# Cross-attention block followed by a top-2 mixture-of-experts feed-forward layer

A Trainium2 kernel in raw Bass, and a series of changes to it. Each change is traced through the code, then its result is given.

The kernel walks through slots of eight per pair of 128-row blocks: each slot handles one head pair of the attention, and later slots also carry expert blocks, gathers and the final combine. The tensor queue computes queries, keys, scores, products and transposes into PSUM. Scalar does exponentials and the high halves of float32r splits, Vector does maxima, sums, low halves, residuals and routing, and Pool does the normalisation of probabilities, scatters and gathers. Vector keeps each pair's routing results, Pool scatters normalised rows to `sorted_x`, expert blocks are loaded by the sync queue, and Pool gathers the results back into `got`. Order between engines comes from counted semaphores, and the general tensor jobs share three PSUM banks by their place in the plan's order.

## The inputs

The reference program's inputs, by name, type and shape:

~~~text
x: float32 [64, 128, 256]
ctx_768: float32 [64, 128, 192]
L0_xattn_Wq: float32 [256, 1024]
L0_xattn_Wkv: float32 [192, 2048]
L0_xattn_Wproj: float32 [1024, 256]
L0_xattn_bproj: float32 [256]
L0_ffn_gate_w: float32 [8, 256]
L0_ffn_expert_w: float32 [8, 256, 256]
L0_ffn_expert_b: float32 [8, 256]
L0_ffn_combine_w: float32 [256, 256]
~~~

## The kernel

This version passes the check below. Parts that the changes do not touch are left out, as marked.

~~~python
from contextlib import ExitStack
import concourse.bass as bass
from concourse import mybir
P = 128
F32 = mybir.dt.float32
F32R = mybir.dt.float32r
U32 = mybir.dt.uint32
I32 = mybir.dt.int32
ALU = mybir.AluOpType
ACT = mybir.ActivationFunctionType
AX_X = mybir.AxisListType.X
HALF = 64
HEAD_PAIRS = 8
SLOTS = HEAD_PAIRS
EPS = 1e-5
ROUND = 8388608.0
CHUNKS = (8, 8, 7, 6, 3)
RING = 3
BANKS = 3
ATTENTION_JOBS = {
    1: [("value", 2, 0)],
    2: [("value", 3, 0)],
# ... lines 23 to 28 left out
KINDS = ("value", "turn_x", "turn_x1", "gate", "rank", "turn_block", "expert", "turn_mixed", "combine")
def per(kind):
    return 4 if kind == "value" else 1
def wait(eng, sem, count):
    if count > 0:
        eng.wait_ge(sem, count)
class Plan:
    def __init__(self, pairs):
# ... lines 37 to 43 left out
        for c, end in enumerate(self.ends):
            at = max(at, SLOTS * (end + 1) + 6)
            for b in range(self.blocks[c]):
                self.turn[at] = (c, b, self.first[c] + b)
                at += 1
            free = max(free, at + 4)
            for m in range(end - CHUNKS[c], end):
                if m >= 2:
                    free = max(free, sorted(self.mix)[m - 2] + 1)
                for k in range(4):
                    while len(self.gather.get(free, [])) >= self.room(free, pairs):
                        free += 1
                    self.gather.setdefault(free, []).append((m, k))
                self.mix[max(free + 2, max(self.mix, default=0) + 2)] = m
                free += 1
# ... lines 59 to 74 left out
            self.jobs_at[s, "early"], self.jobs_at[s, "mid"], self.jobs_at[s, "late"] = early, mid, late
            order += early + mid + late
        self.place = {job: n for n, job in enumerate(order)}
        self.order = order
    def room(self, s, pairs):
        i, u = s // SLOTS, s % SLOTS
        if i < pairs:
            return 0 if u < 4 else 1
        return 4 if i > pairs + 1 else 2
    def bank(self, kind, k):
        return self.place[kind, k] % BANKS
    def before_in_bank(self, kind, k):
        n = self.place[kind, k] - BANKS
        return self.order[n] if n >= 0 else None
def xattn_moe_kernel(nc, x, ctxT, wq, wkv, wkv_rest, wproj, bproj, gateT, expertT, expert_b, combineT, out):
    pairs = x.shape[0] // (2 * P)
    C = x.shape[1]
    D = wq.shape[1]
    E = gateT.shape[1]
    N2 = 2 * P
    plan = Plan(pairs)
    REGION = x.shape[0] + P * (len(CHUNKS) + 1)
    REGIONS = E + 1
    ROWS = REGIONS * REGION
    x_pairs = x.rearrange("(j t p) c -> j p t c", t=2, p=P)
    out_pairs = out.rearrange("(j t p) c -> j p t c", t=2, p=P)
    x1_kept = nc.dram_tensor("x1_kept", [pairs * 2 * P, C], F32, kind="Internal").ap()
    x1_pairs = x1_kept.rearrange("(j t p) c -> j p t c", t=2, p=P)
    sorted_x = nc.dram_tensor("sorted_x", [ROWS, C], F32, kind="Internal").ap()
    sorted_y = [nc.dram_tensor(f"sorted_y{c}", [n * P, C], F32, kind="Internal").ap() for c, n in enumerate(plan.blocks)]
    expert_table = nc.dram_tensor("expert_table", [REGIONS * P, 4 * C], F32, kind="Internal").ap()
    bias_table = nc.dram_tensor("bias_table", [(REGIONS + 1) * 2, C], F32, kind="Internal").ap()
    with ExitStack() as stack:
        def sb(name, shape, dt=F32):
            return stack.enter_context(nc.sbuf_tensor(name, shape, dt))
        def sem(name):
            return stack.enter_context(nc.semaphore(name))
        def hilo(name, shape):
            return [sb(name + "_hi", shape, F32R), sb(name + "_lo", shape, F32R)]
# ... lines 114 to 153 left out
        taken = [0]
        def carve(n, rows):
            at = taken[0]
            taken[0] = at + rows * n
            assert taken[0] <= 8 * D
            piece = flat_stage[:, at:at + rows * n]
            return piece if rows == 1 else piece.rearrange("p (r n) -> p r n", r=rows)
        got = [carve(C, 4) for _ in range(2)]
        x1_back = [carve(2 * C, 1) for _ in range(2)]
        x_block = [carve(C, 1) for _ in range(RING)]
        y_block = [carve(C, 1) for _ in range(RING)]
        th = [carve(C, 1) for _ in range(2)]
        taken[0] = 6 * D
        o_full = carve(P, 2)
        xb = carve(C, 2)
        chosen = carve(E, 4 * max(CHUNKS))
        shifts = carve(E, 4 * max(CHUNKS))
        y_row = carve(4 * max(CHUNKS), 1)
        stats = [sb(f"stats{n}", [P, 2, 6]) for n in (1, 2)]
# ... lines 173 to 206 left out
        qk_ps = stack.enter_context(nc.psum_tensor("qk_ps", [P, 512], F32))
        s_ps = stack.enter_context(nc.psum_tensor("s_ps", [P, 512], F32))
        pT_ps = stack.enter_context(nc.psum_tensor("pT_ps", [P, 512], F32))
        o_ps = stack.enter_context(nc.psum_tensor("o_ps", [P, 512], F32))
        proj_ps = stack.enter_context(nc.psum_tensor("proj_ps", [P, 512], F32))
        gen_ps = [stack.enter_context(nc.psum_tensor(f"gen_ps{b}", [P, 512], F32)) for b in range(BANKS)]
# ... lines 213 to 243 left out
        o_hi, o_lo, xn_done, xn2_done = (sem(n) for n in ("o_hi", "o_lo", "xn_done", "xn2_done"))
        bn_done = [sem(f"bn_done{n}") for n in (1, 2)]
        mv_done = [sem(f"mv_done{n}") for n in (1, 2)]
        top_done, route_step, top_w_done, hot_done, rows_done, blocks_done = (
            sem(n) for n in ("top_done", "route_step", "top_w_done", "hot_done", "rows_done", "blocks_done"))
        ctx_rest = sem("ctx_rest")
        ctx_lo, probs_done, weighted = (
            sem(n) for n in ("ctx_lo", "probs_done", "weighted"))
        eps_done = [sem(f"eps_done{n}") for n in (1, 2)]
        rstd_done = [sem(f"rstd_done{n}") for n in (1, 2)]
        block = stack.enter_context(nc.Block())
        def exists(j):
            return 0 <= j < pairs
        def slots():
            for s in range(-SLOTS, plan.last + 1):
                yield s, s // SLOTS, s % SLOTS
        def blocks_in_ring(r, n):
            return (n - r + RING - 1) // RING
        WEIGHTS = [
# ... lines 263 to 271 left out
        SPLIT = [
# ... lines 273 to 280 left out
        BY_VECTOR, EXPERTS_FROM, COMBINE_SPLIT = 3, 4, len(SPLIT) - 1
        QSCALE = float(HALF) ** -0.5
        @block.sync
        def _(sp):
            def load_x(j):
                wait(sp, made["turn_x"], j)
                sp.dma_start(x_raw[:, :, :], x_pairs[j]).then_inc(x_in, 16)
            def load_ctx(j):
                wait(sp, ctx_hi, j)
                wait(sp, ctx_lo, j)
                wait(sp, ctx_rest, j)
                sp.dma_start(c_raw[:, :, :], ctxT[j].rearrange("p (a n) -> p a n", a=2)).then_inc(c_in, 16)
            def spread_keys(j, p):
                n = j * HEAD_PAIRS + p
                sp.wait_ge(qk_lo, n + 1)
                wait(sp, s_made, n - 1)
                if n < 2:
                    sp.wait_ge(zeroed, 2)
                for h in range(2):
                    rows = slice(h * HALF, (h + 1) * HALF)
                    sp.dma_start(k_s[p % 2][rows, :, h, :].bitcast(F32),
                                 qk_s[p % 2][rows, :, N2:].bitcast(F32)).then_inc(k_in[p % 2], 16)
            def clear_after(c):
                sp.wait_ge(clear_ready, c + 1)
# ... lines 305 to 329 left out
            def load_block(c, b, n):
# ... lines 331 to 341 left out
                if n == 0:
                    sp.wait_ge(bias_stored, 96)
                    sp.wait_ge(dump_cleared, 16)
                wait(sp, made["turn_block"], n - RING + 1)
                row = sp.value_load(blocks[b:b + 1, c, 0:1], min_val=0, max_val=ROWS - P)
                sp.dma_start(x_block[r], sorted_x[bass.ds(row, P), :]).then_inc(x_block_in[r], 16)
                wait(sp, made["expert"], n - RING + 1)
                e = sp.value_load(blocks[b:b + 1, c, 1:2], min_val=0, max_val=E)
                sp.dma_start(w_block[r][:, :, :].bitcast(F32).rearrange("p a n -> p (a n)"),
# ... lines 351 to 353 left out
            def store_block(c, b, n):
                sp.wait_ge(drained["expert"], n + 1)
                sp.dma_start(sorted_y[c][b * P:(b + 1) * P, :], y_block[n % RING]).then_inc(y_stored[n % RING], 16)
# ... lines 357 to 362 left out
            sp.dma_start(bias_raw[E:E + 1, :], bproj.rearrange("(e c) -> e c", c=C)).then_inc(ebias_in, 16)
            for n in range(4, 7):
                load_weights(n)
            load_ctx(1)
            load_x(1)
            for s, i, u in slots():
                if exists(i) and u + 1 < SLOTS:
                    spread_keys(i, u + 1)
                if exists(i + 1) and u + 1 == SLOTS:
                    spread_keys(i + 1, 0)
                if u == 3 and exists(i):
                    wait(sp, x1_done, i)
                    if i == 0:
                        sp.wait_ge(w_lo_pool, 1)
                    sp.dma_start(xb, x_pairs[i]).then_inc(xres_in, 16)
                if u == 3 and exists(i - 1):
                    sp.wait_ge(x1_done, i)
                    sp.dma_start(x1_pairs[i - 1], x1[:, :, :]).then_inc(x1_saved, 16)
                if u == 5 and i >= 0 and exists(i + 2):
                    load_ctx(i + 2)
                    load_x(i + 2)
                if i == 0:
                    if u == 0:
                        keep_bias()
                    keep_expert(u)
                if i == 1 and u == 0:
                    sp.wait_ge(zero_ready, 1)
                    sp.dma_start(sorted_x[E * REGION:E * REGION + max(plan.blocks) * P, :].rearrange("(b p) c -> p b c", p=P),
                                 zero_rows[:, :].unsqueeze(1).broadcast_to([P, max(plan.blocks), C])).then_inc(dump_cleared, 16)
                if u == 0 and i - 1 in plan.ends:
                    clear_after(plan.ends.index(i - 1))
# ... lines 394 to 408 left out
            for b in range(2):
                sp.wait_ge(out_stored[b], 16 * (pairs // 2))
        @block.tensor
        def _(pe):
            def products(out_ap, terms, start=True, stop=True, skip=False):
                for n, (l, r) in enumerate(terms):
                    mm = pe.matmul(out_ap, l, r, start=start and n == 0, stop=stop and n == len(terms) - 1,
                                   skip_group_check=skip)
                return mm
            def three(lhs, rhs, pick_l, pick_r):
                return [(pick_l(lhs[a]), pick_r(rhs[b])) for a, b in ((0, 0), (0, 1), (1, 0))]
            def queries_keys(j, p):
# ... lines 421 to 435 left out
                ]).then_inc(qk_made, 1)
            def scores(j, p):
                pe.wait_ge(k_in[p % 2], 32 * ((j * HEAD_PAIRS + p) // 2 + 1))
                wait(pe, exp_done, j * HEAD_PAIRS + p)
                for t in range(2):
                    mm = products(s_ps[:, t * N2:(t + 1) * N2].rearrange("p (h n) -> p h n", h=2), three(
                        (0, 1), (0, 1), lambda part: qk_s[p % 2][:, part, t * P:(t + 1) * P],
                        lambda part: k_s[p % 2][:, part, :, t * P:(t + 1) * P]))
                mm.then_inc(s_made, 1)
            def turn_probs(j, p):
                pe.wait_ge(probs_done, j * HEAD_PAIRS + p + 1)
                wait(pe, pT_lo, j * HEAD_PAIRS + p)
                for k in range(4):
                    mm = pe.transpose(pT_ps[:, k * P:(k + 1) * P], probs[p % 2][:, k, :], ident[:, :])
                mm.then_inc(pT_made, 1)
            def attend(j, p):
                pe.wait_ge(pT_lo, j * HEAD_PAIRS + p + 1)
                if p % 4 == 0:
                    pe.wait_ge(drained["value"], 4 * j + 2 * (p // 4) + 2)
                wait(pe, o_out, j * HEAD_PAIRS + p)
                for t in range(2):
                    mm = products(o_ps[:, t * N2:(t + 1) * N2], three(
                        v_s, pT_s, lambda v: v[:, t, p * P:(p + 1) * P], lambda q: q[:, t * N2:(t + 1) * N2]))
                mm.then_inc(o_made, 1)
            def project(j, p):
                pe.wait_ge(o_lo, j * HEAD_PAIRS + p + 1)
                if p == 0:
                    wait(pe, x1_done, j)
                    if j == 0:
                        pe.wait_ge(w_lo_pool, 1)
                if j == 0 and p == HEAD_PAIRS - 1:
                    pe.wait_ge(bias_in, 16)
                    pe.wait_ge(const_r, 2)
                for t in range(2):
                    terms = three(o_s[p % 2], wproj_s, lambda o: o[:, t, :], lambda w: w[:, p, :])
                    if p == HEAD_PAIRS - 1:
                        terms.append((ones_s[:, :], pbias[:, :]))
                    mm = products(proj_ps[:, t * C:(t + 1) * C], terms,
                        start=p == 0 and t == 0, stop=p == HEAD_PAIRS - 1, skip=True)
                mm.then_inc(proj_made, 1)
            def value(n, bank):
                j, c, t = n // 4, n % 4 // 2, n % 2
                pe.wait_ge(ctx_lo, j + 1)
                pe.wait_ge(ctx_rest, j + 1)
                if n == 0:
# ... lines 481 to 483 left out
                rows = slice(t * P, (t + 1) * P)
                cols = slice(D + c * 512, D + (c + 1) * 512)
                return products(bank[:, :], [
                    (hi[:, 0, rows], wkv0_s[0][:, cols]), (lo[:, rows], wkv0_s[0][:, cols]),
                    (hi[:, 0, rows], wkv0_s[1][:, cols]),
                    (hi[:, 1, rows], wkvr_s[0][:, cols]), (hi[:, 1, rows], wkvr_s[1][:, cols])])
            def turn_sum(src, bank):
                for t in range(2):
                    for a in range(2):
                        for k in range(2):
                            mm = pe.matmul(bank[:, a * N2 + t * P:a * N2 + (t + 1) * P],
                                           src[:, 2 * t + k, a * P:(a + 1) * P], ident[:, :], is_transpose=True,
                                           start=k == 0, stop=k == 1)
                return mm
            def turn(src, bank):
                for t in range(2):
                    for a in range(2):
                        mm = pe.transpose(bank[:, a * N2 + t * P:a * N2 + (t + 1) * P],
                                          src[:, t, a * P:(a + 1) * P], ident[:, :])
                return mm
# ... lines 504 to 524 left out
            def expert(n, bank):
                pe.wait_ge(drained["turn_block"], n + 1)
                pe.wait_ge(w_block_in[n % RING], 16 * (n // RING + 1))
                pe.wait_ge(b_block_in[n % RING], 16 * (n // RING + 1))
                xs, w = xbT[n % 2], w_block[n % RING]
                terms = []
                for a in range(2):
                    terms += three(xs, (w[:, a, :], w[:, 2 + a, :]), lambda y: y[:, a, :], lambda part: part)
                terms.append((ones_s[:, :], b_block[n % RING][:, :]))
                return products(bank[:, 0:C], terms)
            def combine(m, bank):
                pe.wait_ge(drained["turn_mixed"], m + 1)
                if m == 0:
                    pe.wait_ge(w_lo_pool, COMBINE_SPLIT - BY_VECTOR + 1)
                for t in range(2):
                    terms = []
                    for a in range(2):
                        terms += three(mT_s, wcomb_s, lambda y: y[:, a, t * P:(t + 1) * P], lambda w: w[:, a, :])
                    mm = products(bank[:, t * C:(t + 1) * C], terms)
                return mm
            def general(s, position):
                for kind, n in plan.jobs_at[s, position]:
                    if (before := plan.before_in_bank(kind, n)) is not None:
                        pe.wait_ge(drained[before[0]], before[1] + 1)
                    bank = gen_ps[plan.bank(kind, n)]
                    if kind == "value":
                        mm = value(n, bank)
                    elif kind == "turn_x":
                        pe.wait_ge(xn_done, n + 1)
                        mm = turn(x_raw, bank)
                    elif kind == "turn_x1":
                        pe.wait_ge(xn2_done, n + 1)
                        mm = turn(xn2[n % 2], bank)
                    elif kind == "gate":
                        mm = gate(n, bank)
                    elif kind == "rank":
                        mm = rank(n, bank)
                    elif kind == "turn_block":
                        mm = turn_block(n, bank)
                    elif kind == "expert":
                        mm = expert(n, bank)
                    elif kind == "turn_mixed":
                        pe.wait_ge(weighted, n + 1)
                        mm = turn_sum(got[n % 2], bank)
                    else:
                        mm = combine(n, bank)
                    mm.then_inc(made[kind], 1)
            pe.wait_ge(const_b, 2)
            for s, i, u in slots():
                now, before, nxt = exists(i), exists(i - 1), exists(i + 1)
                if u == 0 and before:
                    turn_probs(i - 1, 7)
                if u > 0 and now:
                    turn_probs(i, u - 1)
                general(s, "early")
                if u < 6 and now:
                    queries_keys(i, u + 2)
                if u >= 6 and nxt:
                    queries_keys(i + 1, u - 6)
                general(s, "mid")
                if u < 2 and before:
                    project(i - 1, 6 + u)
                if u >= 2 and now:
                    project(i, u - 2)
                if u < 7 and now:
                    scores(i, u + 1)
                if u == 7 and nxt:
                    scores(i + 1, 0)
                if u == 0 and before:
                    attend(i - 1, 7)
                if u > 0 and now:
                    attend(i, u - 1)
                general(s, "late")
        @block.scalar
        def _(act):
            def split_hi(sem_in, count, pieces, done):
                act.wait_ge(sem_in, count)
                for to, of in pieces:
                    last = act.copy(to, of)
                last.then_inc(done, 1)
            def weight_hi(n):
                raw, hi, _ = SPLIT[n]
# ... lines 607 to 613 left out
                else:
                    act.wait_ge(w_in[6], 16)
                act.activation(hi, raw, ACT.Copy, scale=QSCALE if n == 0 else 1.0).then_inc(w_hi, 1)
            def keys_values_ctx(j):
                act.wait_ge(c_in, (j + 1) * 16)
                wait(act, made["value"], 4 * (j - 2) + 4)
                wait(act, qk_made, (j - 2) * HEAD_PAIRS + 8)
                act.copy(cT[j % 2][0][:, :, :], c_raw[:, :, :]).then_inc(ctx_hi, 1)
            def exps(j, p):
                n = j * HEAD_PAIRS + p
                act.wait_ge(max_done, n + 1)
                wait(act, pT_made, n - 1)
                for k in range(4):
                    last = act.activation(probs[p % 2][:, k, :], s_ps[:, k * P:(k + 1) * P], ACT.Exp,
                                          bias=neg_max[p % 2][:, k:k + 1])
                last.then_inc(exp_done, 1)
            def qk(j, p):
                n = j * HEAD_PAIRS + p
                wait(act, s_made, n - 1)
                split_hi(qk_made, n + 1, [(qk_s[p % 2][:, 0, :], qk_ps[:, :])], qk_hi)
            def pT(j, p):
                n = j * HEAD_PAIRS + p
                wait(act, o_made, n)
                split_hi(pT_made, n + 1, [(pT_s[0][:, :], pT_ps[:, :])], pT_hi)
            def attended(j, p):
                n = j * HEAD_PAIRS + p
                wait(act, o_lo, n)
                if n == 0:
                    act.wait_ge(w_lo_pool, 1)
                bank = o_ps[:, :].rearrange("p (t n) -> p t n", t=2)
                split_hi(o_made, n + 1, [(o_full[0:HALF, :, :], bank[0:HALF, :, 0:P]),
                                         (o_full[HALF:P, :, :], bank[HALF:P, :, P:N2])], o_out)
            def tanh(n):
                act.wait_ge(made["expert"], n + 1)
                wait(act, drained["expert"], n - 1)
                bank = gen_ps[plan.bank("expert", n)]
                act.activation(th[n % 2], bank[:, 0:C], ACT.Tanh, scale=0.5).then_inc(tanh_done, 1)
            def general(s, position):
                for kind, n in plan.jobs_at[s, position]:
                    bank = gen_ps[plan.bank(kind, n)]
                    if kind == "value":
                        j, c, t = n // 4, n % 4 // 2, n % 2
                        wait(act, o_made, j * HEAD_PAIRS + 4 * c - 4)
                        split_hi(made[kind], n + 1, [(v_s[0][:, t, c * 512:(c + 1) * 512], bank[:, :])], hi_of[kind])
                    elif kind == "turn_x":
                        wait(act, qk_made, (n - 2) * HEAD_PAIRS + 8)
                        to = xT[n % 2][0][:, :, :].rearrange("p a n -> p (a n)")
                        split_hi(made[kind], n + 1, [(to, bank[:, :])], hi_of[kind])
                    elif kind == "turn_x1":
                        wait(act, made["gate"], n)
                        to = x1T[0][:, :, :].rearrange("p a n -> p (a n)")
                        split_hi(made[kind], n + 1, [(to, bank[:, :])], hi_of[kind])
                    elif kind == "turn_block":
                        wait(act, made["expert"], n - 1)
                        to = xbT[n % 2][0][:, :, :].rearrange("p a n -> p (a n)")
                        split_hi(made[kind], n + 1, [(to, bank[:, 0:N2])], hi_of[kind])
                    elif kind == "turn_mixed":
                        wait(act, made["combine"], n)
                        to = mT_s[0][:, :, :].rearrange("p a n -> p (a n)")
                        split_hi(made[kind], n + 1, [(to, bank[:, :])], hi_of[kind])
            def weigh(m):
                act.wait_ge(gathered[m % 2], 64 * (m // 2 + 1))
                act.wait_ge(top_w_done, m + 1)
                for k in range(4):
                    last = act.activation(got[m % 2][:, k, :], got[m % 2][:, k, :], ACT.Copy, scale=top_w[:, m, k:k + 1])
                last.then_inc(weighted, 1)
            def gate_exps(j):
                act.wait_ge(top_done, j + 1)
                for t in range(2):
                    last = act.activation(gate_exp[:, t, :], top8[:, t, :], ACT.Exp,
                                          bias=neg_top[:, t:t + 1], accum_out=gate_sum[:, t:t + 1])
                last.then_inc(gate_exp_done, 1)
            act.wait_ge(zeroed, 2)
            act.activation(neg_top[:, :], minus_half[:, :], ACT.Exp)
            act.wait_ge(const_b, 3)
            act.copy(before_s[:, :], before_f).then_inc(const_r, 1)
            for s, i, u in slots():
                now, before, nxt = exists(i), exists(i - 1), exists(i + 1)
                if now:
                    exps(i, u)
                if u == 0 and before:
                    pT(i - 1, 7)
                if u > 0 and now:
                    pT(i, u - 1)
                if s - 2 in plan.turn:
                    tanh(plan.turn[s - 2][2])
                general(s, "early")
                if u < 6 and now:
                    qk(i, u + 2)
                if u >= 6 and nxt:
                    qk(i + 1, u - 6)
                if u == 7 and before:
                    gate_exps(i - 1)
                if u == 3 and nxt:
                    keys_values_ctx(i + 1)
                general(s, "mid")
                if s in plan.mix:
                    weigh(plan.mix[s])
                if u == 0 and before:
                    attended(i - 1, 7)
                if u > 0 and now:
                    attended(i, u - 1)
                if i == -1 and u == 4:
                    for n in range(BY_VECTOR + 1):
# ... lines 718 to 727 left out
        def _(dve):
            def split_lo(hi_sem, count, pieces, done):
                dve.wait_ge(hi_sem, count)
                for lo, of, hi in pieces:
                    last = dve.tensor_tensor(lo, of, hi.bitcast(F32), ALU.subtract)
                last.then_inc(done, 1)
            def weight_lo(n):
                dve.wait_ge(w_hi, n + 1)
                raw, hi, lo = SPLIT[n]
                if n == 0:
                    dve.scalar_tensor_tensor(out=lo, in0=raw, scalar=QSCALE, in1=hi.bitcast(F32),
                                             op0=ALU.mult, op1=ALU.subtract).then_inc(w_lo_dve, 1)
                else:
                    rows = HALF if n == 2 else P
                    dve.tensor_tensor(lo[0:rows, :], raw[0:rows, :], hi[0:rows, :].bitcast(F32),
                                      ALU.subtract).then_inc(w_lo_dve, 1)
            def norm_stats(n, src):
                for t in range(2):
                    dve.bn_stats(stats[n][:, t, :], src[:, t, :]).then_inc(bn_done[n], 1)
            def stats_ready(j, n):
                dve.wait_ge(bn_done[n], 2 * j + 2)
                wait(dve, (xn_done, xn2_done)[n], j)
            def norm_merge(n):
                for t in range(2):
                    dve.bn_aggr(mv[n][:, t, :], stats[n][:, t, :]).then_inc(mv_done[n], 1)
            def normalise(j, n, src, to, done):
                dve.wait_ge(rstd_done[n], j + 1)
                for t in range(2):
                    last = dve.tensor_scalar(to[:, t, :], src[:, t, :], mv[n][:, t, 0:1], rstd[n][:, t:t + 1],
                                             ALU.subtract, ALU.mult)
                last.then_inc(done, 1)
            def rest_lo(j):
                dve.wait_ge(ctx_hi, j + 1)
                rest = cT[j % 2][0][HALF:P, 1, :]
                dve.tensor_tensor(rest, c_raw[HALF:P, 1, :], rest.bitcast(F32), ALU.subtract).then_inc(ctx_rest, 1)
            def row_max(j, p):
                n = j * HEAD_PAIRS + p
                dve.wait_ge(s_made, n + 1)
                wait(dve, exp_done, n - 1)
                dve.tensor_reduce(neg_max[p % 2][:, :], s_ps[:, :].rearrange("p (k n) -> p k n", k=4), AX_X,
                                  ALU.max, negate=True).then_inc(max_done, 1)
            def inverse(j, p):
                n = j * HEAD_PAIRS + p
                dve.wait_ge(exp_done, n + 1)
                wait(dve, probs_done, n - 1)
                dve.tensor_reduce(sums[p % 2][:, :], probs[p % 2][:, :, :], AX_X, ALU.add).then_inc(sums_done, 1)
                dve.wait_ge(sums_done, n + 1)
                dve.reciprocal(inv_sums[p % 2][:, :], sums[p % 2][:, :]).then_inc(inv_done, 1)
            def qk(j, p):
                split_lo(qk_hi, j * HEAD_PAIRS + p + 1, [
                    (qk_s[p % 2][:, 1, :], qk_ps[:, :], qk_s[p % 2][:, 0, :])], qk_lo)
            def pT(j, p):
                split_lo(pT_hi, j * HEAD_PAIRS + p + 1, [(pT_s[1][:, :], pT_ps[:, :], pT_s[0][:, :])], pT_lo)
            def expert_out(n):
                dve.wait_ge(tanh_done, n + 1)
                wait(dve, y_stored[n % RING], 16 * (n // RING))
                bank = gen_ps[plan.bank("expert", n)]
                dve.scalar_tensor_tensor(out=y_block[n % RING], in0=th[n % 2], scalar=1.0, in1=bank[:, 0:C],
                                         op0=ALU.add, op1=ALU.mult).then_inc(drained["expert"], 1)
            def combined(m):
                dve.wait_ge(made["combine"], m + 1)
                dve.wait_ge(x1_back_in[m % 2], 16 * (m // 2 + 1))
                dve.tensor_tensor(x1_back[m % 2], gen_ps[plan.bank("combine", m)][:, :], x1_back[m % 2],
                                  ALU.add).then_inc(drained["combine"], 1)
            def add_residual(j):
                dve.wait_ge(proj_made, j * HEAD_PAIRS + 8)
                dve.wait_ge(xres_in, (j + 1) * 16)
                wait(dve, x1_saved, 16 * j)
                wait(dve, xn2_done, j)
                flat_x1, flat_xb = (y.rearrange("p t c -> p (t c)") for y in (x1[:, :, :], xb))
                dve.tensor_tensor(flat_x1, proj_ps[:, :], flat_xb, ALU.add).then_inc(x1_done, 1)
# ... lines 799 to 832 left out
            def route_weights(j):
                dve.wait_ge(gate_exp_done, j + 1)
                link(dve.reciprocal(gate_inv[:, :], gate_sum[:, :]))
                dve.scalar_tensor_tensor(out=top_w[:, j, :].rearrange("p (t k) -> p t k", k=2), in0=gate_exp[:, :, 0:2],
                                         scalar=0.5, in1=gate_inv[:, :].unsqueeze(2).broadcast_to([P, 2, 2]),
                                         op0=ALU.mult, op1=ALU.mult).then_inc(top_w_done, 1)
            def chosen_of(j):
                n = j - (plan.ends[plan.chunk_of[j]] - CHUNKS[plan.chunk_of[j]])
                return chosen[:, 4 * n:4 * n + 4, :]
            def route_rows(j, bank):
                dve.wait_ge(made["rank"], j + 1)
                link(dve.tensor_tensor(row_now[:, :, :], bank[:, 0:2 * E].rearrange("p (t e) -> p t e", t=2),
                                       filled[:, 0:E].unsqueeze(1).broadcast_to([P, 2, E]), ALU.add))
                dve.tensor_tensor(filled[:, 0:E], filled[:, 0:E], bank[:, 2 * E:3 * E], ALU.add).then_inc(
                    drained["rank"], 1)
                link(dve.tensor_tensor(row_sel[:, :, :].rearrange("p (t k) e -> p t k e", k=2),
# ... lines 849 to 853 left out
            def list_blocks(c, j):
# ... lines 855 to 867 left out
                link(dve.tensor_reduce(block_at[:, :], picked[:, :, :], AX_X, ALU.add))
                dve.tensor_tensor(blocks[:, c, :], block_at[:, :], block_row[:, :], ALU.add).then_inc(blocks_done, 1)
                end, n = plan.ends[c], 4 * CHUNKS[c]
                rows = row_f[:, end - CHUNKS[c]:end, :].rearrange("p j k -> p (j k)")
# ... lines 872 to 875 left out
                dve.tensor_tensor(y_row_of[:, end - CHUNKS[c]:end, :].rearrange("p j k -> p (j k)"), y_row[:, 0:n], rows,
                                  ALU.add).then_inc(y_rows_done, 1)
                dve.tensor_copy(clear_at[:, c, :], filled[:, 0:E]).then_inc(clear_ready, 1)
                dve.tensor_copy(begun[:, 0:E], rounded[2][:, 0:E])
                dve.wait_ge(clear_ready, c + 1)
                link(dve.tensor_copy(filled[:, 0:E], rounded[2][:, 0:E]))
            def general(s, position):
                for kind, n in plan.jobs_at[s, position]:
                    bank = gen_ps[plan.bank(kind, n)]
                    if kind == "value":
                        c, t = n % 4 // 2, n % 2
                        cols = slice(c * 512, (c + 1) * 512)
                        split_lo(hi_of[kind], n + 1, [(v_s[1][:, t, cols], bank[:, :], v_s[0][:, t, cols])],
                                 drained[kind])
                    elif kind in ("turn_x", "turn_x1", "turn_mixed"):
                        hi, lo = (y[:, :, :].rearrange("p a n -> p (a n)") for y in
                                  {"turn_x": xT[n % 2], "turn_x1": x1T, "turn_mixed": mT_s}[kind])
                        split_lo(hi_of[kind], n + 1, [(lo, bank[:, :], hi)], drained[kind])
                    elif kind == "turn_block":
                        hi, lo = (y[:, :, :].rearrange("p a n -> p (a n)") for y in xbT[n % 2])
                        split_lo(hi_of[kind], n + 1, [(lo, bank[:, 0:N2], hi)], drained[kind])
                    elif kind == "gate":
                        gate_logits(n, bank)
                    elif kind == "rank":
                        route_rows(n, bank)
                        if n + 1 in plan.ends:
                            list_blocks(plan.ends.index(n + 1), n)
# ... lines 903 to 910 left out
            dve.wait_ge(const_a, 1)
            dve.wait_ge(const_c, 2)
            dve.tensor_copy(block_row[:, 0:1], block_row_i[:, :])
            for s, i, u in slots():
                now, before, nxt = exists(i), exists(i - 1), exists(i + 1)
                if now:
                    inverse(i, u)
                if u == 0 and before:
                    pT(i - 1, 7)
                if u > 0 and now:
                    pT(i, u - 1)
                if u == 2 and before:
                    add_residual(i - 1)
                general(s, "early")
                if s - 2 in plan.turn:
                    expert_out(plan.turn[s - 2][2])
                if s - 3 in plan.mix:
                    combined(plan.mix[s - 3])
                if u < 6 and now:
                    qk(i, u + 2)
                if u >= 6 and nxt:
                    qk(i + 1, u - 6)
                general(s, "mid")
                if u < 7 and now:
                    row_max(i, u + 1)
                if u == 7 and nxt:
                    row_max(i + 1, 0)
                if u == 0 and nxt:
                    dve.wait_ge(x_in, (i + 2) * 16)
                    norm_stats(0, x_raw)
                    stats_ready(i + 1, 0)
                    norm_merge(0)
                if u == 2 and before:
                    dve.wait_ge(x1_done, i)
                    norm_stats(1, x1)
                    stats_ready(i - 1, 1)
                    norm_merge(1)
                if u == 2 and nxt:
                    normalise(i + 1, 0, x_raw, x_raw, xn_done)
                if u == 3 and before:
                    wait(dve, made["turn_x1"], i - 1)
                    wait(dve, scattered[(i - 1) % 2], 64 * ((i - 1) // 2))
                    normalise(i - 1, 1, x1, xn2[(i - 1) % 2], xn2_done)
                if u == 4 and nxt:
                    rest_lo(i + 1)
                if u == 6 and before:
                    route_top(i - 1)
                if u == 0 and exists(i - 2):
                    route_weights(i - 2)
                if i == -1 and u == 4:
                    for n in range(BY_VECTOR):
                        weight_lo(n)
                    dve.wait_ge(ebias_hi, 1)
                    dve.tensor_tensor(bias_s[1][:, :], bias_raw[:, :], bias_s[0][:, :].bitcast(F32),
                                      ALU.subtract).then_inc(ebias_lo, 1)
                if i == 0 and u == 2:
# ... lines 967 to 970 left out
        def _(pool):
            def weight_lo(n):
                pool.wait_ge(w_hi, n + 1)
                raw, hi, lo = SPLIT[n]
                pool.tensor_tensor(lo, raw, hi.bitcast(F32), ALU.subtract).then_inc(w_lo_pool, 1)
            def split_ctx_lo(j):
                pool.wait_ge(ctx_hi, j + 1)
                hi, lo = cT[j % 2]
                pool.tensor_tensor(lo[:, :], c_raw[:, 0, :], hi[:, 0, :].bitcast(F32),
                                   ALU.subtract).then_inc(ctx_lo, 1)
            def rsqrt(j, n):
                pool.wait_ge(mv_done[n], 2 * j + 2)
                wait(pool, rstd_done[n], j)
                pool.tensor_tensor(var_eps[n][:, :], mv[n][:, :, 1], eps[:, :], ALU.add).then_inc(eps_done[n], 1)
                pool.wait_ge(eps_done[n], j + 1)
                pool.tensor_tensor(rstd[n][:, :], var_eps[n][:, :], minus_half[:, :], ALU.pow).then_inc(rstd_done[n], 1)
            def normalise_probs(j, p):
                pool.wait_ge(inv_done, j * HEAD_PAIRS + p + 1)
                b = p % 2
                pool.tensor_tensor(probs[b][:, :, :], probs[b][:, :, :],
                                   inv_sums[b][:, :].unsqueeze(2).broadcast_to([P, 4, P]),
                                   ALU.mult).then_inc(probs_done, 1)
            def split_attended(j, p):
                n = j * HEAD_PAIRS + p
# ... lines 995 to 1000 left out
            def scatter(j, k):
                if k == 0:
                    pool.wait_ge(xn2_done, j + 1)
                    pool.wait_ge(rows_done, j + 1)
                    if j in plan.ends:
                        pool.wait_ge(cleared, 16 * E * (plan.ends.index(j) + 1))
                pool.indirect_dma_start(
                    out=sorted_x, out_offset=bass.IndirectOffsetOnAxis(ap=row_of[:, j % 4, k:k + 1], axis=0),
                    in_=xn2[j % 2][:, k // 2, :], in_offset=None).then_inc(scattered[j % 2], 16)
            def gather(m, k):
                c = plan.chunk_of[m]
                through = plan.first[c] + plan.blocks[c]
                if k == 0:
                    for r in range(RING):
                        pool.wait_ge(y_stored[r], 16 * blocks_in_ring(r, through))
                    pool.wait_ge(y_rows_done, c + 1)
                    wait(pool, made["turn_mixed"], m - 1)
                pool.indirect_dma_start(
                    out=got[m % 2][:, k, :], out_offset=None, in_=sorted_y[c],
                    in_offset=bass.IndirectOffsetOnAxis(ap=y_row_of[:, m, k:k + 1], axis=0)).then_inc(
                        gathered[m % 2], 16)
            for b in range(2):
                pool.memset(k_s[b][:, :, :, :].bitcast(F32), 0.0)
            for r in range(RING):
                pool.memset(b_block[r][:, :].bitcast(F32), 0.0)
            pool.memset(pbias[:, :].bitcast(F32), 0.0)
            pool.memset(eps[:, :], EPS)
            pool.memset(minus_half[:, :], -0.5).then_inc(zeroed, 2)
            pool.memset(ident[:, :], 0.0).then_inc(const_b, 1)
            pool.wait_ge(const_b, 1)
            pool.affine_select(out=ident[:, :], in_=ident[:, :], compare_op=ALU.not_equal, fill=1.0, base=0,
# ... lines 1032 to 1039 left out
            for s, i, u in slots():
# ... lines 1041 to 1045 left out
                if now:
                    normalise_probs(i, u)
                if u == 1 and nxt:
                    rsqrt(i + 1, 0)
                if u == 2 and before:
                    rsqrt(i - 1, 1)
                if u < 4 and exists(i - 2):
                    scatter(i - 2, u)
                for m, k in plan.gather.get(s, []):
                    gather(m, k)
                if u == 3 and nxt:
                    split_ctx_lo(i + 1)
                if i == -1 and u == 4:
# ... lines 1059 to 1063 left out
def kernel(x, ctx_768, L0_xattn_Wq, L0_xattn_Wkv, L0_xattn_Wproj, L0_xattn_bproj, L0_ffn_gate_w,
# ... lines 1065 to 1069 left out
    B, S, C = x.shape
    K = ctx.shape[2]
# ... lines 1072 to 1089 left out
    args = [nc.dram_tensor(k, v.shape, mybir.dt.from_np(v.dtype), kind="ExternalInput").ap() for k, v in arrays.items()]
    args.append(nc.dram_tensor("out_dram", (B * S, C), F32, kind="ExternalOutput").ap())
# ... lines 1092 to 1095 left out
~~~

## The check

Each version is built for the chip and then run in the instruction-level simulator with its race detector on. The run must end, and the outputs must be finite and agree with the reference within bounds. A version can fail by a data race (a PSUM bank conflict among them), a semaphore race, a deadlock, NaN or inf, wrong values, a read of memory that it has not written, or a refusal by the build. The simulator fills memory that was never written with NaN and refuses most reads of bytes that still belong to an earlier tile.

## Change 1, to the kernel above

This one passes the check and is taken as given; a later change starts from it.

~~~diff
--- before.py
+++ after.py
@@ -49,7 +49,7 @@
             free = max(free, at + 4)
             for m in range(end - CHUNKS[c], end):
                 if m >= 2:
-                    free = max(free, sorted(self.mix)[m - 2] + 1)
+                    free = max(free, sorted(self.mix)[m - 2])
                 for k in range(4):
                     while len(self.gather.get(free, [])) >= self.room(free, pairs):
                         free += 1
@@ -78,9 +78,7 @@
         self.order = order
     def room(self, s, pairs):
         i, u = s // SLOTS, s % SLOTS
-        if i < pairs:
-            return 0 if u < 4 else 1
-        return 4 if i > pairs + 1 else 2
+        return 4 if i > pairs + 1 else 1 if u < 4 else 2
     def bank(self, kind, k):
         return self.place[kind, k] % BANKS
     def before_in_bank(self, kind, k):
~~~

## Change 2, to the kernel above

~~~diff
--- before.py
+++ after.py
@@ -160,10 +160,11 @@
             return piece if rows == 1 else piece.rearrange("p (r n) -> p r n", r=rows)
         got = [carve(C, 4) for _ in range(2)]
         x1_back = [carve(2 * C, 1) for _ in range(2)]
+        mixed = [carve(C, 2) for _ in range(2)]
         x_block = [carve(C, 1) for _ in range(RING)]
         y_block = [carve(C, 1) for _ in range(RING)]
         th = [carve(C, 1) for _ in range(2)]
-        taken[0] = 6 * D
+        assert taken[0] == 6 * D
         o_full = carve(P, 2)
         xb = carve(C, 2)
         chosen = carve(E, 4 * max(CHUNKS))
@@ -247,8 +248,8 @@
         top_done, route_step, top_w_done, hot_done, rows_done, blocks_done = (
             sem(n) for n in ("top_done", "route_step", "top_w_done", "hot_done", "rows_done", "blocks_done"))
         ctx_rest = sem("ctx_rest")
-        ctx_lo, probs_done, weighted = (
-            sem(n) for n in ("ctx_lo", "probs_done", "weighted"))
+        ctx_lo, probs_done, weighted, mixed_done = (
+            sem(n) for n in ("ctx_lo", "probs_done", "weighted", "mixed_done"))
         eps_done = [sem(f"eps_done{n}") for n in (1, 2)]
         rstd_done = [sem(f"rstd_done{n}") for n in (1, 2)]
         block = stack.enter_context(nc.Block())
~~~

The change carves a two-deep `mixed` buffer between `x1_back` and `x_block`, replaces the reset of `taken[0]` to `6 * D` by an assertion, and declares the semaphore `mixed_done`. Two things are to be checked: whether the pieces carved before `o_full` add up to exactly `6 * D`, and whether the shifted `x_block`, `y_block` and `th` are first written only after the staged weights beneath them have been read.

`got` takes 8C columns, `x1_back` 4C, `mixed` 4C, `x_block` 3C, `y_block` 3C and `th` 2C, together 24C. C is 256, because `add_residual` adds the 512-column `proj_ps` to a flattened width of 2C. D is 1024, eight head pairs of 128 columns. So 24 × 256 = 6144 = 6 × 1024: the assertion holds and `o_full` stays where it was.

`x_block` now starts at 4096, `y_block` at 4864 and `th` at 5632. Their first user is block 0, planned no earlier than `SLOTS * (end + 1) + 6` = 78. The printed weight splits stand under `if i == -1 and u == 4:`, slot -4. Block 0's row is loaded from `blocks`, which `list_blocks` fills after pair 7's rank, and that pair's `xn2` used Pool's `rsqrt(7, 1)` of slot 66. `th` and `y_block` are written in slot 80, after `made["expert"]`. The Trainium skill's TensorE page gives Scalar, Vector and GpSimd strict FIFO queues, so the increments of later instructions that this chain waits for cover the slot -4 reads, which therefore come before all three writes.

Verdict: it passes the check.

Result: the version passed the check.

## Change 3, on top of change 2

This one passes the check and is taken as given; some later changes start from it.

~~~diff
--- before.py
+++ after.py
@@ -367,10 +367,6 @@
             load_ctx(1)
             load_x(1)
             for s, i, u in slots():
-                if exists(i) and u + 1 < SLOTS:
-                    spread_keys(i, u + 1)
-                if exists(i + 1) and u + 1 == SLOTS:
-                    spread_keys(i + 1, 0)
                 if u == 3 and exists(i):
                     wait(sp, x1_done, i)
                     if i == 0:
@@ -379,6 +375,10 @@
                 if u == 3 and exists(i - 1):
                     sp.wait_ge(x1_done, i)
                     sp.dma_start(x1_pairs[i - 1], x1[:, :, :]).then_inc(x1_saved, 16)
+                if exists(i) and u + 1 < SLOTS:
+                    spread_keys(i, u + 1)
+                if exists(i + 1) and u + 1 == SLOTS:
+                    spread_keys(i + 1, 0)
                 if u == 5 and i >= 0 and exists(i + 2):
                     load_ctx(i + 2)
                     load_x(i + 2)
@@ -488,14 +488,6 @@
                     (hi[:, 0, rows], wkv0_s[0][:, cols]), (lo[:, rows], wkv0_s[0][:, cols]),
                     (hi[:, 0, rows], wkv0_s[1][:, cols]),
                     (hi[:, 1, rows], wkvr_s[0][:, cols]), (hi[:, 1, rows], wkvr_s[1][:, cols])])
-            def turn_sum(src, bank):
-                for t in range(2):
-                    for a in range(2):
-                        for k in range(2):
-                            mm = pe.matmul(bank[:, a * N2 + t * P:a * N2 + (t + 1) * P],
-                                           src[:, 2 * t + k, a * P:(a + 1) * P], ident[:, :], is_transpose=True,
-                                           start=k == 0, stop=k == 1)
-                return mm
             def turn(src, bank):
                 for t in range(2):
                     for a in range(2):
@@ -565,8 +557,8 @@
                     elif kind == "expert":
                         mm = expert(n, bank)
                     elif kind == "turn_mixed":
-                        pe.wait_ge(weighted, n + 1)
-                        mm = turn_sum(got[n % 2], bank)
+                        pe.wait_ge(mixed_done, n + 1)
+                        mm = turn(mixed[n % 2], bank)
                     else:
                         mm = combine(n, bank)
                     mm.then_inc(made[kind], 1)
@@ -708,8 +700,6 @@
                 if u == 3 and nxt:
                     keys_values_ctx(i + 1)
                 general(s, "mid")
-                if s in plan.mix:
-                    weigh(plan.mix[s])
                 if u == 0 and before:
                     attended(i - 1, 7)
                 if u > 0 and now:
@@ -915,33 +905,29 @@
             for s, i, u in slots():
                 now, before, nxt = exists(i), exists(i - 1), exists(i + 1)
                 if now:
-                    inverse(i, u)
+                    row_max(i, u)
                 if u == 0 and before:
                     pT(i - 1, 7)
                 if u > 0 and now:
                     pT(i, u - 1)
-                if u == 2 and before:
-                    add_residual(i - 1)
+                if now:
+                    inverse(i, u)
                 general(s, "early")
                 if s - 2 in plan.turn:
                     expert_out(plan.turn[s - 2][2])
-                if s - 3 in plan.mix:
-                    combined(plan.mix[s - 3])
                 if u < 6 and now:
                     qk(i, u + 2)
                 if u >= 6 and nxt:
                     qk(i + 1, u - 6)
-                general(s, "mid")
-                if u < 7 and now:
-                    row_max(i, u + 1)
-                if u == 7 and nxt:
-                    row_max(i + 1, 0)
+                if s - 3 in plan.mix:
+                    combined(plan.mix[s - 3])
                 if u == 0 and nxt:
                     dve.wait_ge(x_in, (i + 2) * 16)
                     norm_stats(0, x_raw)
                     stats_ready(i + 1, 0)
                     norm_merge(0)
                 if u == 2 and before:
+                    add_residual(i - 1)
                     dve.wait_ge(x1_done, i)
                     norm_stats(1, x1)
                     stats_ready(i - 1, 1)
@@ -958,6 +944,7 @@
                     route_top(i - 1)
                 if u == 0 and exists(i - 2):
                     route_weights(i - 2)
+                general(s, "mid")
                 if i == -1 and u == 4:
                     for n in range(BY_VECTOR):
                         weight_lo(n)
@@ -1015,11 +1002,20 @@
                     for r in range(RING):
                         pool.wait_ge(y_stored[r], 16 * blocks_in_ring(r, through))
                     pool.wait_ge(y_rows_done, c + 1)
-                    wait(pool, made["turn_mixed"], m - 1)
+                    wait(pool, mixed_done, m - 1)
                 pool.indirect_dma_start(
                     out=got[m % 2][:, k, :], out_offset=None, in_=sorted_y[c],
                     in_offset=bass.IndirectOffsetOnAxis(ap=y_row_of[:, m, k:k + 1], axis=0)).then_inc(
                         gathered[m % 2], 16)
+            def mix(m):
+                pool.wait_ge(gathered[m % 2], 64 * (m // 2 + 1))
+                pool.wait_ge(top_w_done, m + 1)
+                y = got[m % 2]
+                pool.tensor_tensor(y, y, top_w[:, m, :].unsqueeze(2).broadcast_to([P, 4, C]),
+                                   ALU.mult).then_inc(weighted, 1)
+                pool.wait_ge(weighted, m + 1)
+                wait(pool, made["turn_mixed"], m - 1)
+                pool.tensor_tensor(mixed[m % 2], y[:, 0:4:2, :], y[:, 1:4:2, :], ALU.add).then_inc(mixed_done, 1)
             for b in range(2):
                 pool.memset(k_s[b][:, :, :, :].bitcast(F32), 0.0)
             for r in range(RING):
@@ -1050,6 +1046,8 @@
                     rsqrt(i + 1, 0)
                 if u == 2 and before:
                     rsqrt(i - 1, 1)
+                if s in plan.mix:
+                    mix(plan.mix[s])
                 if u < 4 and exists(i - 2):
                     scatter(i - 2, u)
                 for m, k in plan.gather.get(s, []):
~~~

## Change 4, to the kernel above

~~~diff
--- before.py
+++ after.py
@@ -919,13 +919,9 @@
                     pT(i - 1, 7)
                 if u > 0 and now:
                     pT(i, u - 1)
-                if u == 2 and before:
-                    add_residual(i - 1)
                 general(s, "early")
                 if s - 2 in plan.turn:
                     expert_out(plan.turn[s - 2][2])
-                if s - 3 in plan.mix:
-                    combined(plan.mix[s - 3])
                 if u < 6 and now:
                     qk(i, u + 2)
                 if u >= 6 and nxt:
@@ -935,12 +931,15 @@
                     row_max(i, u + 1)
                 if u == 7 and nxt:
                     row_max(i + 1, 0)
+                if s - 3 in plan.mix:
+                    combined(plan.mix[s - 3])
                 if u == 0 and nxt:
                     dve.wait_ge(x_in, (i + 2) * 16)
                     norm_stats(0, x_raw)
                     stats_ready(i + 1, 0)
                     norm_merge(0)
                 if u == 2 and before:
+                    add_residual(i - 1)
                     dve.wait_ge(x1_done, i)
                     norm_stats(1, x1)
                     stats_ready(i - 1, 1)
~~~

The change moves the Vector calls `add_residual` and `combined` from before `general(s, "early")` and `qk` respectively to after `row_max` in the same slot. Two things are to be checked: whether `x1_done` can be raised without `row_max` first needing `scores` queued behind `project`'s wait on it, and whether `drained["combine"]` arrives before any tensor job that `general(s, "mid")` awaits needs its bank.

In slot 10, where i = 1 and u = 2, Vector reaches `row_max(i, u + 1)`. This is `row_max(1, 3)` with n = 11, and it waits for `s_made` at 12. `scores(1, 2)` in slot 9 brought the count to 11. The twelfth is `scores(1, 3)`, which the tensor queue issues in slot 10 after `project(1, 0)`. With p == 0 that call runs `wait(pe, x1_done, j)` with j = 1. The first increment of `x1_done` belongs to `add_residual(0)`, which now stands behind `row_max` in this same slot. Vector waits at 11 of 12 for the tensor queue, and the tensor queue waits at 0 of 1 for Vector. Slot 2 escapes because j = 0 makes the wait empty.

`combined(m)` also moves behind `general(s, "mid")`. A mid job three places after `combine(m)`, if the plan puts one in that slot, would wait for `drained["combine"]` at m + 1, while Vector, inside that list, would wait for that job: a possible second circle. Mixes lie beyond slot 78, so slot 10 stops the kernel first.

Verdict: it deadlocks.

Result: the version deadlocked.

~~~text
DeadlockException: Deadlock detected!
simulate(): machine quiescent with 21 timeline(s) still parked — deadlock:
  Core 0: DVE waits for PE, PE waits for DVE.
  Core 0: DVE is stuck at I-31048 (EventSemaphore, just before kernel.py:767): s_made (Sem157) is 11
~~~

## Change 5, on top of change 3

~~~diff
--- before.py
+++ after.py
@@ -49,7 +49,7 @@
             free = max(free, at + 4)
             for m in range(end - CHUNKS[c], end):
                 if m >= 2:
-                    free = max(free, sorted(self.mix)[m - 2] + 1)
+                    free = max(free, sorted(self.mix)[m - 2])
                 for k in range(4):
                     while len(self.gather.get(free, [])) >= self.room(free, pairs):
                         free += 1
@@ -78,9 +78,7 @@
         self.order = order
     def room(self, s, pairs):
         i, u = s // SLOTS, s % SLOTS
-        if i < pairs:
-            return 0 if u < 4 else 1
-        return 4 if i > pairs + 1 else 2
+        return 4 if i > pairs + 1 else 1 if u < 4 else 2
     def bank(self, kind, k):
         return self.place[kind, k] % BANKS
     def before_in_bank(self, kind, k):
@@ -367,6 +365,10 @@
             load_ctx(1)
             load_x(1)
             for s, i, u in slots():
+                if exists(i) and u + 1 < SLOTS:
+                    spread_keys(i, u + 1)
+                if exists(i + 1) and u + 1 == SLOTS:
+                    spread_keys(i + 1, 0)
                 if u == 3 and exists(i):
                     wait(sp, x1_done, i)
                     if i == 0:
@@ -375,10 +377,6 @@
                 if u == 3 and exists(i - 1):
                     sp.wait_ge(x1_done, i)
                     sp.dma_start(x1_pairs[i - 1], x1[:, :, :]).then_inc(x1_saved, 16)
-                if exists(i) and u + 1 < SLOTS:
-                    spread_keys(i, u + 1)
-                if exists(i + 1) and u + 1 == SLOTS:
-                    spread_keys(i + 1, 0)
                 if u == 5 and i >= 0 and exists(i + 2):
                     load_ctx(i + 2)
                     load_x(i + 2)
@@ -565,6 +563,8 @@
             pe.wait_ge(const_b, 2)
             for s, i, u in slots():
                 now, before, nxt = exists(i), exists(i - 1), exists(i + 1)
+                if now:
+                    scores(i, u)
                 if u == 0 and before:
                     turn_probs(i - 1, 7)
                 if u > 0 and now:
@@ -579,10 +579,6 @@
                     project(i - 1, 6 + u)
                 if u >= 2 and now:
                     project(i, u - 2)
-                if u < 7 and now:
-                    scores(i, u + 1)
-                if u == 7 and nxt:
-                    scores(i + 1, 0)
                 if u == 0 and before:
                     attend(i - 1, 7)
                 if u > 0 and now:
@@ -664,12 +660,6 @@
                         wait(act, made["combine"], n)
                         to = mT_s[0][:, :, :].rearrange("p a n -> p (a n)")
                         split_hi(made[kind], n + 1, [(to, bank[:, :])], hi_of[kind])
-            def weigh(m):
-                act.wait_ge(gathered[m % 2], 64 * (m // 2 + 1))
-                act.wait_ge(top_w_done, m + 1)
-                for k in range(4):
-                    last = act.activation(got[m % 2][:, k, :], got[m % 2][:, k, :], ACT.Copy, scale=top_w[:, m, k:k + 1])
-                last.then_inc(weighted, 1)
             def gate_exps(j):
                 act.wait_ge(top_done, j + 1)
                 for t in range(2):
@@ -682,12 +672,12 @@
             act.copy(before_s[:, :], before_f).then_inc(const_r, 1)
             for s, i, u in slots():
                 now, before, nxt = exists(i), exists(i - 1), exists(i + 1)
-                if now:
-                    exps(i, u)
                 if u == 0 and before:
                     pT(i - 1, 7)
                 if u > 0 and now:
                     pT(i, u - 1)
+                if now:
+                    exps(i, u)
                 if s - 2 in plan.turn:
                     tanh(plan.turn[s - 2][2])
                 general(s, "early")
~~~

The change loosens the gather plan, restores `spread_keys` to the slot's head, starts each tensor slot with `scores(i, u)`, puts `exps` after `pT` on the Scalar queue and deletes the uncalled `weigh`. Two things are to be checked: whether `scores`, `row_max`, `pT` and `exps` form no cycle of waits within a slot, and whether `mix(m - 2)` precedes `gather(m, k)` on Pool wherever they share a slot.

Let n = 8i + u. `scores(i, u)` heads the tensor slot and waits for `exp_done` at n, from `exps` of slot s - 1, and for `k_in`, whose `spread_keys` was issued in sync's slot s - 1. Vector's first call, `row_max(i, u)`, needs only that `s_made` and older `exps`. `turn_probs` of pair n - 1 needs `probs_done` at n, from Pool's slot s - 1; Scalar's `pT` follows it and Vector's `pT` follows Scalar's. `exps(i, u)`, now behind Scalar's `pT`, waits for `max_done` at n + 1, which Vector raised before its own `pT`. `inverse(i, u)` comes last. Every edge runs forward.

Pool tests `if s in plan.mix:` before its loop over `plan.gather.get(s, [])`. Mix slots rise by at least 2, so `sorted(self.mix)[m - 2]` is pair m - 2's slot, and no gather of m lies below it. `mix(m - 2)`, which brings `mixed_done` to m - 1, therefore precedes `gather(m, 0)`, which waits for m - 1. Its own gathers lie two or more slots back, and Vector's `combined(m - 4)` has awaited the combine that follows pair m - 4's transpose in an earlier slot.

Verdict: it passes the check.

Result: the version passed the check.

## Change 6, on top of change 3

~~~diff
--- before.py
+++ after.py
@@ -49,7 +49,7 @@
             free = max(free, at + 4)
             for m in range(end - CHUNKS[c], end):
                 if m >= 2:
-                    free = max(free, sorted(self.mix)[m - 2] + 1)
+                    free = max(free, sorted(self.mix)[m - 2])
                 for k in range(4):
                     while len(self.gather.get(free, [])) >= self.room(free, pairs):
                         free += 1
@@ -78,9 +78,7 @@
         self.order = order
     def room(self, s, pairs):
         i, u = s // SLOTS, s % SLOTS
-        if i < pairs:
-            return 0 if u < 4 else 1
-        return 4 if i > pairs + 1 else 2
+        return 4 if i > pairs + 1 else 1 if u < 4 else 2
     def bank(self, kind, k):
         return self.place[kind, k] % BANKS
     def before_in_bank(self, kind, k):
@@ -565,6 +563,8 @@
             pe.wait_ge(const_b, 2)
             for s, i, u in slots():
                 now, before, nxt = exists(i), exists(i - 1), exists(i + 1)
+                if now:
+                    scores(i, u)
                 if u == 0 and before:
                     turn_probs(i - 1, 7)
                 if u > 0 and now:
@@ -579,10 +579,6 @@
                     project(i - 1, 6 + u)
                 if u >= 2 and now:
                     project(i, u - 2)
-                if u < 7 and now:
-                    scores(i, u + 1)
-                if u == 7 and nxt:
-                    scores(i + 1, 0)
                 if u == 0 and before:
                     attend(i - 1, 7)
                 if u > 0 and now:
@@ -664,12 +660,6 @@
                         wait(act, made["combine"], n)
                         to = mT_s[0][:, :, :].rearrange("p a n -> p (a n)")
                         split_hi(made[kind], n + 1, [(to, bank[:, :])], hi_of[kind])
-            def weigh(m):
-                act.wait_ge(gathered[m % 2], 64 * (m // 2 + 1))
-                act.wait_ge(top_w_done, m + 1)
-                for k in range(4):
-                    last = act.activation(got[m % 2][:, k, :], got[m % 2][:, k, :], ACT.Copy, scale=top_w[:, m, k:k + 1])
-                last.then_inc(weighted, 1)
             def gate_exps(j):
                 act.wait_ge(top_done, j + 1)
                 for t in range(2):
~~~

The change loosens the gather plan, issues `scores(i, u)` at the head of its own tensor slot instead of late in the previous one, and deletes the uncalled `weigh`. Two things are to be checked: whether `spread_keys`, placed behind the sync queue's `x1_done` waits, can always raise `k_in` for those `scores`, and whether `gather`'s wait on `mixed_done` is met by a `mix` earlier in Pool's order.

At u == 3 the sync queue waits for `x1_done` at i before `spread_keys(i, 4)`, which feeds `scores(i, 4)` at the head of the next tensor slot. `add_residual(i - 1)` brings `x1_done` to i in Vector's slot u == 2. It waits for `proj_made` at 8i, from `project(i - 1, 7)` at u == 1, and for `xres_in` and `x1_saved`, whose transfers sync issued a pair earlier. Ahead of it Vector needs `scores(i, 2)`, whose keys were spread at u == 1, and `queries_keys(i, 4)`; the tensor queue issues both before `project(i, 0)` waits for `x1_done`. `spread_keys(i, 4)` then finds `qk_lo` at 8i + 5 from Vector's `qk(i, 4)`, also ahead of `add_residual`. Nothing in the chain needs `scores(i, 4)`, so `k_in` rises.

`gather(m, 0)` waits for `mixed_done` at m - 1, which `mix(m - 2)` raises. The plan now allows both in one slot, `sorted(self.mix)[m - 2]`, and never puts the gather lower. Pool's slot runs `mix(plan.mix[s])` before `scatter` and the gather loop, so the increment is issued before the wait on the same queue. The deleted `weigh` has no call left in this version.

Verdict: it passes the check.

Result: the version passed the check.

## Change 7, on top of change 1

~~~diff
--- before.py
+++ after.py
@@ -705,8 +705,6 @@
                 if u == 3 and nxt:
                     keys_values_ctx(i + 1)
                 general(s, "mid")
-                if s in plan.mix:
-                    weigh(plan.mix[s])
                 if u == 0 and before:
                     attended(i - 1, 7)
                 if u > 0 and now:
@@ -912,18 +910,16 @@
             for s, i, u in slots():
                 now, before, nxt = exists(i), exists(i - 1), exists(i + 1)
                 if now:
-                    inverse(i, u)
+                    row_max(i, u)
                 if u == 0 and before:
                     pT(i - 1, 7)
                 if u > 0 and now:
                     pT(i, u - 1)
-                if u == 2 and before:
-                    add_residual(i - 1)
+                if now:
+                    inverse(i, u)
                 general(s, "early")
                 if s - 2 in plan.turn:
                     expert_out(plan.turn[s - 2][2])
-                if s - 3 in plan.mix:
-                    combined(plan.mix[s - 3])
                 if u < 6 and now:
                     qk(i, u + 2)
                 if u >= 6 and nxt:
@@ -933,12 +929,15 @@
                     row_max(i, u + 1)
                 if u == 7 and nxt:
                     row_max(i + 1, 0)
+                if s - 3 in plan.mix:
+                    combined(plan.mix[s - 3])
                 if u == 0 and nxt:
                     dve.wait_ge(x_in, (i + 2) * 16)
                     norm_stats(0, x_raw)
                     stats_ready(i + 1, 0)
                     norm_merge(0)
                 if u == 2 and before:
+                    add_residual(i - 1)
                     dve.wait_ge(x1_done, i)
                     norm_stats(1, x1)
                     stats_ready(i - 1, 1)
~~~

The change removes the Scalar call to `weigh`, adds `row_max(i, u)` at the head of the Vector slot beside the existing `row_max` calls, and moves `inverse`, `add_residual` and `combined` later in that slot. Two things are to be checked: whether `weighted` still reaches the count that the tensor queue awaits before `turn_sum`, and whether `max_done` counts match the `neg_max` that each `exps` reads.

`weigh` ends in `last.then_inc(weighted, 1)`, and the diff drops its call, while `turn_mixed` still runs `pe.wait_ge(weighted, n + 1)`. That wait would never be met, but the first block is planned no earlier than slot 78 and mixes come after it. `add_residual`, now behind `row_max(1, 3)`, would also close a circle with `project(1, 0)` and its wait on `x1_done`, in slot 10.

Slot -1 comes first. There Vector runs `row_max(i + 1, 0)`: `row_max(0, 0)` writes `neg_max[0]` and raises `max_done` to 1. Slot 0 opens with the new `row_max(i, u)`, which is `row_max(0, 0)` again. With n = 0, `s_made` at 1 is already met and `wait(dve, exp_done, n - 1)` has a negative count, so it emits nothing. No wait for the first write's completion separates the two writes of `neg_max[0]`, and the Trainium skill's VectorE page says that the DRAIN between Vector instructions is no data-visibility fence. The writes race. The count suffers too: `max_done` is 2 with only pair 0's maxima, which admits `exps(0, 1)` before `neg_max[1]` is written.

Verdict: it fails with a data race.

Result: the version failed with a data race.

~~~text
RaceCondition: Single-core race (core 0)
WRITE(neg_max0) without proper synchronization with prior op WRITE(neg_max0) which is DVE instruction #57, but this WRITE is only synchronized with DVE instructions through #54.
Prior Instruction I-30695 : DVE TensorReduce wait:S[s_made]>=1 out=[dt.float32@neg_max0_set:[[4, 128], [1, 4]]] in=[dt.float32@s_ps_set:[[512, 128], [128, 4], [1, 128]]] op=AluOpType.max axis=AxisListType.X negate=True  update:S[max_done]++1
Current Instruction I-30697 : DVE TensorReduce wait:S[s_made]>=1 out=[dt.float32@neg_max0_set:[[4, 128], [1, 4]]] in=[dt.float32@s_ps_set:[[512, 128], [128, 4], [1, 128]]] op=AluOpType.max axis=AxisListType.X negate=True  update:S[max_done]++1
~~~
